# A change to a kernel

A Trainium2 kernel in Tile. Each change is traced through the code before it is run; then its result is given, and at the end why.

## The reference

~~~python
import numpy as np
import jax
import jax.numpy as jnp
def _softmax(x, axis=-1):
    return jax.nn.softmax(x, axis=axis)
def _gelu(x):
    return jax.nn.gelu(x, approximate=True)
def _silu(x):
    return jax.nn.silu(x)
def _sigmoid(x):
    return jax.nn.sigmoid(x)
def _layernorm(x, axis=-1, eps=1e-05):
    m = jnp.mean(x, axis=axis, keepdims=True)
    v = jnp.var(x, axis=axis, keepdims=True)
    return (x - m) / jnp.sqrt(v + eps)
def _scatter_add(tgt, idx, src, axis=0):
    return tgt.at[idx].add(src)
def _segment_sum(src, seg, n):
    return jax.ops.segment_sum(src, seg, n)
kernel_name = 'mk_sandwich_d1_jaxref_r4_2d3a0d'
def setup_inputs(seed: int=0):
    np.random.seed(seed)
    _w = jnp.asarray
    def _L0_attn_setup():
        import jax, jax.numpy as jnp
        import numpy as np
        D_MODEL = 512
        NHEAD = 16
        HEAD_DIM = D_MODEL // NHEAD
        B, L = (4, 1024)
        LN_EPS = 1e-05
        def _decay_lambda(beta):
            tiny = jnp.finfo(jnp.float32).tiny
            return jnp.clip(1.0 - jnp.power(2.0, -beta), tiny, 1.0 - 1e-09)
        def _retention_scan(v, lam):
            v_t = jnp.moveaxis(v, 1, 0)
            lam_b = lam[None, :, None]
            def step(state, vt):
                state = lam_b * state + vt
                return (state, state)
            init = jnp.zeros_like(v_t[0])
            _, out = jax.lax.scan(step, init, v_t)
            return jnp.moveaxis(out, 0, 1)
        def _layernorm(y, gamma, beta):
            mu = jnp.mean(y, axis=-1, keepdims=True)
            var = jnp.mean(jnp.square(y - mu), axis=-1, keepdims=True)
            return (y - mu) * jax.lax.rsqrt(var + LN_EPS) * gamma + beta
        key = jax.random.key(seed)
        ks = jax.random.split(key, 8)
        s = 1.0 / np.sqrt(D_MODEL)
        x = jax.random.normal(ks[0], (B, L, D_MODEL), dtype=jnp.float32)
        Wq = jax.random.uniform(ks[1], (D_MODEL, D_MODEL), jnp.float32, -s, s)
        Wv = jax.random.uniform(ks[2], (D_MODEL, D_MODEL), jnp.float32, -s, s)
        Wo = jax.random.uniform(ks[3], (D_MODEL, D_MODEL), jnp.float32, -s, s)
        Wg = jax.random.uniform(ks[4], (D_MODEL, D_MODEL), jnp.float32, -s, s)
        ln_gamma = jnp.ones((D_MODEL,), jnp.float32)
        ln_beta = jnp.zeros((D_MODEL,), jnp.float32)
        beta = 5.0 + 1.0 * (jnp.arange(NHEAD, dtype=jnp.float32) / float(NHEAD))
        return {'x': x, 'Wq': Wq, 'Wv': Wv, 'Wo': Wo, 'Wg': Wg, 'ln_gamma': ln_gamma, 'ln_beta': ln_beta, 'beta': beta}
    _L0_attn_in = _L0_attn_setup()
    def _L0_ffn_setup():
        import jax, jax.numpy as jnp
        import numpy as np
        B, S, H, I = (1, 64, 512, 1536)
        def _quantized_matmul(x, w, scale):
            wq = w.astype(jnp.float8_e4m3fn).astype(x.dtype)
            y = jnp.einsum('bsi,io->bso', x, wq)
            return y * scale
        key = jax.random.key(seed)
        ks = jax.random.split(key, 7)
        return {'x': jax.random.normal(ks[0], (B, S, H), dtype=jnp.float32), 'gate_w': jax.random.normal(ks[1], (H, I), dtype=jnp.float32) * 0.02, 'up_w': jax.random.normal(ks[2], (H, I), dtype=jnp.float32) * 0.02, 'down_w': jax.random.normal(ks[3], (I, H), dtype=jnp.float32) * 0.02, 'gate_scale': jax.random.uniform(ks[4], (I,), dtype=jnp.float32, minval=0.5, maxval=1.5), 'up_scale': jax.random.uniform(ks[5], (I,), dtype=jnp.float32, minval=0.5, maxval=1.5), 'down_scale': jax.random.uniform(ks[6], (H,), dtype=jnp.float32, minval=0.5, maxval=1.5)}
    _L0_ffn_in = _L0_ffn_setup()
    _d = {'L0_attn_x': _L0_attn_in['x'], 'L0_attn_Wq': _L0_attn_in['Wq'], 'L0_attn_Wv': _L0_attn_in['Wv'], 'L0_attn_Wo': _L0_attn_in['Wo'], 'L0_attn_Wg': _L0_attn_in['Wg'], 'L0_attn_ln_gamma': _L0_attn_in['ln_gamma'], 'L0_attn_ln_beta': _L0_attn_in['ln_beta'], 'L0_attn_beta': _L0_attn_in['beta'], 'L0_ffn_gate_w': _L0_ffn_in['gate_w'], 'L0_ffn_up_w': _L0_ffn_in['up_w'], 'L0_ffn_down_w': _L0_ffn_in['down_w'], 'L0_ffn_gate_scale': _L0_ffn_in['gate_scale'], 'L0_ffn_up_scale': _L0_ffn_in['up_scale'], 'L0_ffn_down_scale': _L0_ffn_in['down_scale']}
    _x0 = _d['L0_attn_x']
    _d['L0_attn_x'] = jax.random.normal(jax.random.fold_in(jax.random.key(seed), 1), (4, 1024, 512), dtype=_x0.dtype)
    del _x0
    return _d
def reference(L0_attn_x, L0_attn_Wq, L0_attn_Wv, L0_attn_Wo, L0_attn_Wg, L0_attn_ln_gamma, L0_attn_ln_beta, L0_attn_beta, L0_ffn_gate_w, L0_ffn_up_w, L0_ffn_down_w, L0_ffn_gate_scale, L0_ffn_up_scale, L0_ffn_down_scale):
    def _L0_attn_ref(x, Wq, Wv, Wo, Wg, ln_gamma, ln_beta, beta):
        import jax, jax.numpy as jnp
        import numpy as np
        D_MODEL = 512
        NHEAD = 16
        HEAD_DIM = D_MODEL // NHEAD
        B, L = (4, 1024)
        LN_EPS = 1e-05
        def _decay_lambda(beta):
            tiny = jnp.finfo(jnp.float32).tiny
            return jnp.clip(1.0 - jnp.power(2.0, -beta), tiny, 1.0 - 1e-09)
        def _retention_scan(v, lam):
            v_t = jnp.moveaxis(v, 1, 0)
            lam_b = lam[None, :, None]
            def step(state, vt):
                state = lam_b * state + vt
                return (state, state)
            init = jnp.zeros_like(v_t[0])
            _, out = jax.lax.scan(step, init, v_t)
            return jnp.moveaxis(out, 0, 1)
        def _layernorm(y, gamma, beta):
            mu = jnp.mean(y, axis=-1, keepdims=True)
            var = jnp.mean(jnp.square(y - mu), axis=-1, keepdims=True)
            return (y - mu) * jax.lax.rsqrt(var + LN_EPS) * gamma + beta
        Bsz, Ls, D = x.shape
        lam = _decay_lambda(beta)
        q = (x @ Wq.T).reshape(Bsz, Ls, NHEAD, HEAD_DIM)
        v = (x @ Wv.T).reshape(Bsz, Ls, NHEAD, HEAD_DIM)
        ret = _retention_scan(v, lam)
        out = (q * ret).reshape(Bsz, Ls, D)
        out = _layernorm(out, ln_gamma, ln_beta)
        g = jax.nn.silu(x @ Wg.T)
        out = out * g
        return out @ Wo.T
    def _L0_ffn_ref(x, gate_w, up_w, down_w, gate_scale, up_scale, down_scale):
        import jax, jax.numpy as jnp
        import numpy as np
        B, S, H, I = (1, 64, 512, 1536)
        def _quantized_matmul(x, w, scale):
            wq = w.astype(jnp.float8_e4m3fn).astype(x.dtype)
            y = jnp.einsum('bsi,io->bso', x, wq)
            return y * scale
        gate = jax.nn.silu(_quantized_matmul(x, gate_w, gate_scale))
        up = _quantized_matmul(x, up_w, up_scale)
        fuse = gate * up
        return _quantized_matmul(fuse, down_w, down_scale)
    x = L0_attn_x
    x = x + _layernorm(_L0_attn_ref(_layernorm(x, axis=-1), L0_attn_Wq, L0_attn_Wv, L0_attn_Wo, L0_attn_Wg, L0_attn_ln_gamma, L0_attn_ln_beta, L0_attn_beta), axis=-1)
    x = x + _layernorm(_L0_ffn_ref(_layernorm(x, axis=-1), L0_ffn_gate_w, L0_ffn_up_w, L0_ffn_down_w, L0_ffn_gate_scale, L0_ffn_up_scale, L0_ffn_down_scale), axis=-1)
    return x
~~~

## The kernel

This version passes the check below.

~~~python
import math
from contextlib import ExitStack
import concourse.bass as bass
import concourse.tile as tile
from concourse import mybir
from concourse.bass import ds, ts
from concourse.masks import make_identity
from concourse._compat import with_exitstack
F32 = mybir.dt.float32
I32 = mybir.dt.int32
F32R = mybir.dt.float32r
F8 = mybir.dt.float8e4
AF = mybir.ActivationFunctionType
ALU = mybir.AluOpType
P = 128
EPS = 1e-5
TINY = 2.0**-126
@with_exitstack
def retention_ffn_sandwich(
    ctx: ExitStack,
    tc: tile.TileContext,
    x: bass.AP,
    wqT: bass.AP,
    wvT: bass.AP,
    woT: bass.AP,
    wgT: bass.AP,
    gamma: bass.AP,
    lnb: bass.AP,
    beta: bass.AP,
    gate_w: bass.AP,
    up_w: bass.AP,
    down_w: bass.AP,
    gate_s: bass.AP,
    up_s: bass.AP,
    down_s: bass.AP,
    out: bass.AP,
    seq: int,
):
    nc = tc.nc
    NT, D = x.shape
    I = gate_w.shape[1]
    NC = D // P
    NI = I // P
    TB = 512
    NS = TB // P
    NB = NT // TB
    const = ctx.enter_context(tc.tile_pool(name="const", bufs=1))
    wpool = ctx.enter_context(tc.tile_pool(name="weights", bufs=1))
    xpool = ctx.enter_context(tc.tile_pool(name="x", bufs=2 * NS))
    big = ctx.enter_context(tc.tile_pool(name="big", bufs=1))
    work = ctx.enter_context(tc.tile_pool(name="work", bufs=2))
    small = ctx.enter_context(tc.tile_pool(name="small", bufs=3))
    dram = ctx.enter_context(tc.tile_pool(name="dram", bufs=2 * NS, space=bass.MemoryType.DRAM))
    ps_a = ctx.enter_context(tc.tile_pool(name="ps_a", bufs=2, space=bass.MemoryType.PSUM))
    ps_f = ctx.enter_context(tc.tile_pool(name="ps_f", bufs=2, space=bass.MemoryType.PSUM))
    ps_d = ctx.enter_context(tc.tile_pool(name="ps_d", bufs=1, space=bass.MemoryType.PSUM))
    class InOrder:
        def __init__(self, engine):
            self.engine = engine
        def __getattr__(self, name):
            op = getattr(self.engine, name)
            return lambda *args, **kwargs: tc.keep_in_program_order(op(*args, **kwargs))
    pe, dve, act, pool, sp = (
        InOrder(e) for e in (nc.tensor, nc.vector, nc.scalar, nc.gpsimd, nc.sync)
    )
    def load_x(t, s, queues):
        xt = xpool.tile([P, D], F32, tag="x", name=f"x_{t}_{s}")
        w = D // len(queues)
        for h, queue in enumerate(queues):
            queue.dma_start(xt[:, ts(h, w)], x[ds(t * TB + s * P, P), ts(h, w)])
        return xt
    x_first = [load_x(0, s, [sp, act]) for s in range(NS)]
    def load_const(src, cols, name):
        t = const.tile([P, cols], F32, tag=name, name=name)
        act.dma_start(t, src)
        return t
    def load_square(src, name):
        w = wpool.tile([P, NC, D], F32, tag=name, name=name)
        v = src.rearrange("(c p) f -> p c f", p=P)
        for h in range(2):
            sp.dma_start(w[:, 2 * h : 2 * h + 2, :], v[:, 2 * h : 2 * h + 2, :])
        return w
    beta_sb = load_const(beta, NC, "beta_sb")
    wv_sb = load_square(wvT, "wv_sb")
    wq_sb = load_square(wqT, "wq_sb")
    gamma_sb = load_const(gamma, NC, "gamma_sb")
    lnb_sb = load_const(lnb, NC, "lnb_sb")
    gs_sb = load_const(gate_s, NI, "gs_sb")
    us_sb = load_const(up_s, NI, "us_sb")
    ds_sb = load_const(down_s.to_broadcast([P, D]), D, "ds_sb")
    gate_sb = wpool.tile([P, NC, I], F32R, tag="gate_sb", name="gate_sb")
    up_sb = wpool.tile([P, NC, I], F32R, tag="up_sb", name="up_sb")
    down_sb = wpool.tile([P, NI, D], F32R, tag="down_sb", name="down_sb")
    gate_v = gate_w.rearrange("(c p) f -> p c f", p=P)
    up_v = up_w.rearrange("(c p) f -> p c f", p=P)
    down_v = down_w.rearrange("(c p) f -> p c f", p=P)
    PW = 2 * NC * P
    pieces = []
    for h in range(NI // 2):
        pieces += [
            (gate_sb[:, :, ts(h, 2 * P)], gate_v[:, :, ts(h, 2 * P)]),
            (up_sb[:, :, ts(h, 2 * P)], up_v[:, :, ts(h, 2 * P)]),
            (down_sb[:, ts(h, 2), :], down_v[:, ts(h, 2), :]),
        ]
    ident = const.tile([P, P], F32, tag="ident", name="ident")
    make_identity(nc, ident)
    mean_w = const.tile([P, P], F32, tag="mean_w", name="mean_w")
    dve.memset(mean_w, 1.0 / D)
    eps_sb = const.tile([P, 1], F32, tag="eps_sb", name="eps_sb")
    dve.memset(eps_sb, EPS)
    neg_low = const.tile([P, 1], F32, tag="neg_low", name="neg_low")
    dve.memset(neg_low, -(2.0**-6))
    low_unit = const.tile([P, 1], F32, tag="low_unit", name="low_unit")
    dve.memset(low_unit, 1.5 * 2.0**14)
    neg_max = const.tile([P, 1], F32, tag="neg_max", name="neg_max")
    dve.memset(neg_max, -448.0)
    nhalf = const.tile([P, NS], F32, tag="nhalf", name="nhalf")
    dve.memset(nhalf, -0.5)
    carry = const.tile([P, NC], F32, tag="carry", name="carry")
    NF = 2 * NI
    over = const.tile([P, NF], F32, tag="over", name="over")
    lam = const.tile([P, NC], F32, tag="lam", name="lam")
    def decay():
        act.activation(lam, beta_sb, AF.Exp, scale=-math.log(2.0))
        dve.tensor_scalar(lam, lam, -1.0, 1.0, ALU.mult, ALU.add)
        dve.tensor_scalar(lam, lam, TINY, 1.0, ALU.max, ALU.min)
    def scratch(n):
        t = big.tile([P, 4, PW], F32, tag="x1n", name=f"scr_{n}", bufs=2)
        return [(t[:, 2 * j, :], t[:, 2 * j + 1, :]) for j in range(2)]
    s0, s1 = scratch(0), scratch(1)
    NFIRST = 8
    places = [(s0, s1)[n % 2][n // 2 % 2] for n in range(NFIRST)]
    places += [s1[n % 2] for n in range(len(pieces) - NFIRST)]
    freed_by = [
        max((m for m in range(n) if places[m] is places[n]), default=None)
        for n in range(len(pieces))
    ]
    def as_dst(z, n):
        return z.rearrange("p (a b) -> p a b", a=pieces[n][0].shape[1])
    def load_piece(n):
        sp.dma_start(as_dst(places[n][0], n), pieces[n][1])
    def round_weights():
        def unit(n):
            w, c = places[n]
            dve.tensor_scalar(c.bitcast(I32), w.bitcast(I32), 0x7F800000, None, ALU.bitwise_and)
            act.activation(c, c, AF.Relu, bias=neg_low)
            act.activation(c, c, AF.Identity, scale=1.5 * 2.0**20, bias=low_unit)
        def finish(n):
            w, c = places[n]
            dve.tensor_tensor(w, w, c, ALU.add)
            yield
            dve.tensor_tensor(pieces[n][0], as_dst(w, n), as_dst(c, n), ALU.subtract)
            for m in range(n + 1, len(pieces)):
                if freed_by[m] == n:
                    load_piece(m)
            yield
        unit(0)
        yield
        for n in range(len(pieces)):
            early = n + 1 < NFIRST
            if not early:
                yield from finish(n)
            if n + 1 < len(pieces):
                unit(n + 1)
                yield
            if early:
                yield from finish(n)
    rounding = round_weights()
    def rounds(n):
        for _ in range(n):
            next(rounding, None)
    def find_over():
        k = 0
        for j in range(4):
            for w in (gate_sb, up_sb, down_sb):
                v = w[:, ts(j, NI // 4), :] if w is down_sb else w[:, :, ts(j, I // 4)]
                for sign in (1.0, -1.0):
                    seen = work.tile(list(v.shape), F8, tag="tok", name=f"seen_{k}", bufs=4)
                    act.activation(
                        seen, v.bitcast(F32), AF.Relu, bias=neg_max, scale=sign,
                        accum_out=over[:, k : k + 1], saturate=False,
                    )
                    k += 1
                    yield
    search = find_over()
    def pass_over():
        total = small.tile([P, 1], F32, tag="total", name="total", bufs=1)
        dve.reduce_sum(total, over, mybir.AxisListType.X)
        po = ps_tile("over_all")
        pe.matmul(po[:, :1], mean_w, total, start=True, stop=True)
        dve.tensor_scalar(total, po[:, :1], 3e38, 3e38, ALU.mult, ALU.mult)
        dve.tensor_scalar(total, total, 0.0, None, ALU.mult)
        dve.tensor_scalar(ds_sb, ds_sb, total, None, ALU.add)
    def stats(src, mv):
        st = small.tile([P, 6], F32, tag="st", name="st")
        dve.bn_stats(st, src)
        dve.bn_aggr(mv, st)
    def rstd_in_place(var, n):
        pool.tensor_scalar(var, var, EPS, 1.0, ALU.add, ALU.mult)
        pool.tensor_tensor(var, var, nhalf[:, :n], ALU.pow)
    def moments(src):
        mv = small.tile([P, 2], F32, tag="mv", name="mv")
        stats(src, mv)
        rstd_in_place(mv[:, 1:2], 1)
        return mv
    def center_scale(dst, src, mv):
        dve.tensor_scalar(dst, src, mv[:, 0:1], mv[:, 1:2], ALU.subtract, ALU.mult)
    def project(po, w, col, parts):
        for c in range(NC):
            for h, part in enumerate(parts):
                pe.matmul(
                    po, w[:, c, ts(col, P)], part[:, c, :],
                    start=(c == 0 and h == 0), stop=(c == NC - 1 and h == len(parts) - 1),
                )
    def ps_tile(name):
        return ps_a.tile([P, TB], F32, tag="pa", name=name)
    def turn(src, name):
        pt = ps_a.tile([P, NC, P], F32, tag="pa", name=name)
        for c in range(NC):
            pe.transpose(pt[:, c, :], src[:, ts(c, P)], ident)
        return pt
    class Retention:
        def __init__(self, t, xt=None):
            self.t = t
            self.xt = xt or [load_x(t, s, [sp]) for s in range(NS)]
            self.mv = small.tile([P, NS, 2], F32, tag="mv4", name=f"mv4_{t}", bufs=2)
            self.pv, self.pq, self.ret, self.g = {}, {}, {}, {}
            self.po, self.mvo, self.x1n, self.kept = {}, {}, {}, {}
        def stats(self, s):
            stats(self.xt[s], self.mv[:, s, :])
        def rstd(self, s=None):
            if s is None:
                rstd_in_place(self.mv[:, :, 1], NS)
            else:
                rstd_in_place(self.mv[:, s, 1:2], 1)
        def new_xnT(self):
            self.xnT = big.tile([P, NC, TB], F32, tag="xnT", name=f"xnT_{self.t}")
        def norm_x(self, s):
            tag, bufs = ("tok", 4) if self.t < 2 else ("xn", 2)
            xn = work.tile([P, D], F32, tag=tag, name=f"xn_{self.t}_{s}", bufs=bufs)
            center_scale(xn, self.xt[s], self.mv[:, s, :])
            self.x1n[s] = xn
        def turn_x(self, s):
            act.copy(self.xnT[:, :, ts(s, P)], turn(self.x1n.pop(s), f"ptx_{self.t}_{s}"))
        def v(self, c):
            self.pv[c] = ps_tile(f"pv_{self.t}_{c}")
            project(self.pv[c], wv_sb, c, [self.xnT])
        def scan(self, c):
            home = big if self.t == 1 and c > 1 else work
            tag, bufs = ("fuse", 3) if home is big else ("ret", 2)
            self.ret[c] = ret = home.tile([P, TB], F32, tag=tag, name=f"ret_{self.t}_{c}", bufs=bufs)
            first = (self.t * TB) % seq == 0
            dve.tensor_tensor_scan(
                ret,
                lam[:, c : c + 1].to_broadcast([P, TB]),
                self.pv.pop(c),
                0.0 if first else carry[:, c : c + 1],
                ALU.mult,
                ALU.add,
            )
            dve.tensor_copy(carry[:, c : c + 1], ret[:, TB - 1 : TB])
        def q(self, c):
            self.pq[c] = ps_tile(f"pq_{self.t}_{c}")
            project(self.pq[c], wq_sb, c, [self.xnT])
        def y_of(self, c):
            if c == 0:
                self.y = big.tile([P, NC, TB], F32, tag="y", name=f"y_{self.t}")
                self.sum = work.tile([P, TB], F32, tag="rstd", name=f"ysum_{self.t}", bufs=1)
            y = self.y
            dve.tensor_tensor(y[:, c, :], self.pq.pop(c), self.ret.pop(c), ALU.mult)
            if c == 1:
                pool.tensor_tensor(self.sum, y[:, 0, :], y[:, 1, :], ALU.add)
            elif c > 1:
                pool.tensor_tensor(self.sum, self.sum, y[:, c, :], ALU.add)
        def mean(self):
            self.mu = ps_tile(f"mu_{self.t}")
            pe.matmul(self.mu, mean_w, self.sum, start=True, stop=True)
        def center(self):
            y = self.y
            self.sum = work.tile([P, TB], F32, tag="rstd", name=f"sqsum_{self.t}", bufs=1)
            for c in range(NC):
                dve.tensor_tensor(y[:, c, :], y[:, c, :], self.mu, ALU.subtract)
                if c == 0:
                    act.activation(self.sum, y[:, 0, :], AF.Square)
                else:
                    sq = work.tile([P, TB], F32, tag="ret", name=f"sq_{self.t}_{c}")
                    act.activation(sq, y[:, c, :], AF.Square)
                    pool.tensor_tensor(self.sum, self.sum, sq, ALU.add)
        def var(self):
            var = ps_tile(f"var_{self.t}")
            pe.matmul(var, mean_w, self.sum, start=True, stop=True)
            self.sum = work.tile([P, TB], F32, tag="rstd", name=f"rstd_{self.t}", bufs=1)
            act.activation(self.sum, var, AF.Sqrt, bias=eps_sb)
        def rstd_y(self):
            dve.reciprocal(self.sum, self.sum)
        def g_of(self, c):
            pg = ps_tile(f"pg_{self.t}_{c}")
            project(pg, wg_sb, c, [self.xnT])
            self.g[c] = work.tile([P, TB], F32, tag="sg", name=f"g_{self.t}_{c}", bufs=3)
            act.activation(self.g[c], pg, AF.Silu)
        def z(self, c):
            y = self.y
            dve.scalar_tensor_tensor(
                y[:, c, :], y[:, c, :], gamma_sb[:, c : c + 1], self.sum, ALU.mult, ALU.mult
            )
            dve.scalar_tensor_tensor(
                y[:, c, :], y[:, c, :], lnb_sb[:, c : c + 1], self.g.pop(c), ALU.add, ALU.mult
            )
        def o(self, s):
            self.po[s] = ps_tile(f"po_{self.t}_{s}")
            for c in range(NC):
                pe.matmul(
                    self.po[s], self.y[:, c, ts(s, P)], wo_sb[:, c, :],
                    start=(c == 0), stop=(c == NC - 1),
                )
        def o_moments(self, s):
            self.mvo[s] = moments(self.po[s])
        def x1_of(self, s):
            self.x1n[s] = work.tile([P, D], F32, tag="tok", name=f"x1n_{self.t}_{s}", bufs=4)
            center_scale(self.x1n[s], self.po.pop(s), self.mvo[s])
            pool.tensor_tensor(self.xt[s], self.xt[s], self.x1n[s], ALU.add)
            self.kept[s] = dram.tile([P, D], F32, tag="kept", name=f"kept_{self.t}_{s}")
            sp.dma_start(self.kept[s], self.xt[s])
        def x1_moments(self, s):
            self.mvo[s] = moments(self.xt[s])
        def x1n_of(self, s):
            center_scale(self.x1n[s], self.xt[s], self.mvo.pop(s))
        def turn_x1n(self, s):
            if s == 0:
                self.x1nT = big.tile(
                    [P, 2, NC, TB], F32R, tag="x1n", name=f"x1nT_{self.t}", bufs=2
                )
                self.pt = {}
            self.pt[s] = turn(self.x1n.pop(s), f"pt1_{self.t}_{s}")
            act.copy(self.x1nT[:, 0, :, ts(s, P)], self.pt[s])
        def rest_of(self, s):
            hi, lo = self.x1nT[:, 0, :, ts(s, P)], self.x1nT[:, 1, :, ts(s, P)]
            dve.tensor_tensor(lo, self.pt.pop(s), hi, ALU.subtract)
    class Ffn:
        def __init__(self, a):
            self.t, self.kept = a.t, a.kept
            self.parts = [a.x1nT[:, 0, :, :], a.x1nT[:, 1, :, :]]
            self.f, self.g = {}, {}
        def gate(self, i):
            pg = ps_f.tile([P, TB], F32, tag="pf", name=f"pfg_{self.t}_{i}")
            project(pg, gate_sb, i, self.parts)
            self.g[i] = work.tile([P, TB], F32, tag="sg", name=f"gate_{self.t}_{i}", bufs=3)
            act.activation(self.g[i], pg, AF.Silu, scale=gs_sb[:, i : i + 1])
        def up(self, i):
            self.pu = ps_f.tile([P, TB], F32, tag="pf", name=f"pfu_{self.t}_{i}")
            project(self.pu, up_sb, i, self.parts)
        def fuse(self, i):
            g = self.g[i]
            dve.scalar_tensor_tensor(g, self.pu, us_sb[:, i : i + 1], g, ALU.mult, ALU.mult)
            f = big.tile([P, 2, TB], F32R, tag="fuse", name=f"fuse_{self.t}_{i}", bufs=3)
            act.copy(f[:, 0, :], g)
            self.f[i] = f
        def rest(self, i):
            f = self.f[i]
            dve.tensor_tensor(f[:, 1, :], self.g.pop(i), f[:, 0, :], ALU.subtract)
        def sums(self):
            self.pds = [
                ps_d.tile([P, D], F32, tag=f"pd{s}", name=f"pd_{self.t}_{s}") for s in range(NS)
            ]
        def down(self, i, tokens=None):
            f = self.f[i]
            for s in range(NS) if tokens is None else tokens:
                for h in range(2):
                    pe.matmul(
                        self.pds[s], f[:, h, ts(s, P)], down_sb[:, i, :],
                        start=(i == 0 and h == 0), stop=(i == NI - 1 and h == 1),
                    )
        def fetch(self):
            self.x1 = []
            for s in range(NS):
                x1 = xpool.tile([P, D], F32, tag="x", name=f"x1_{self.t}_{s}")
                sp.dma_start(x1, self.kept[s])
                self.x1.append(x1)
            self.d = [None] * NS
            self.mv = small.tile([P, NS, 2], F32, tag="mv4", name=f"mvd_{self.t}", bufs=2)
        def scale(self, s):
            self.d[s] = work.tile([P, D], F32, tag="tok", name=f"d_{self.t}_{s}", bufs=4)
            dve.tensor_tensor(self.d[s], self.pds[s], ds_sb, ALU.mult)
        def stats(self, s):
            stats(self.d[s], self.mv[:, s, :])
        def rstd(self, s=None):
            if s is None:
                rstd_in_place(self.mv[:, :, 1], NS)
            else:
                rstd_in_place(self.mv[:, s, 1:2], 1)
        def norm(self, s):
            center_scale(self.d[s], self.d[s], self.mv[:, s, :])
        def shift(self, s):
            mean, rstd = self.mv[:, s, 0:1], self.mv[:, s, 1:2]
            pool.tensor_scalar(mean, mean, -1.0, 1.0, ALU.mult, ALU.mult)
            pool.tensor_tensor(mean, mean, rstd, ALU.mult)
            act.activation(self.d[s], self.d[s], AF.Identity, bias=mean, scale=rstd)
        def add(self, s, engine=pool):
            engine.tensor_tensor(self.d[s], self.d[s], self.x1[s], ALU.add)
            sp.dma_start(out[ds(self.t * TB + s * P, P), :], self.d[s])
    def warm(n):
        for _ in range(n):
            pe.matmul(idle, mean_w, mean_w, start=True, stop=True)
    idle = ps_f.tile([P, P], F32, tag="pf", name="idle")
    for n in range(4):
        load_piece(n)
    wg_sb = load_square(wgT, "wg_sb")
    a = Retention(0, x_first)
    a.new_xnT()
    warm(14)
    a.stats(0)
    a.rstd(0)
    for s in range(NS):
        if s + 1 < NS:
            a.stats(s + 1)
            a.rstd(s + 1)
        a.norm_x(s)
        a.turn_x(s)
        warm(2)
    decay()
    b = Retention(1)
    wo_sb = load_square(woT, "wo_sb")
    for c in range(NC):
        a.v(c)
        a.scan(c)
        rounds((1, 2, 2, 2)[c])
        a.q(c)
        a.y_of(c)
        rounds((3, 3, 3, 0)[c])
    a.g_of(0)
    a.mean()
    for s in range(NS):
        b.stats(s)
    b.rstd()
    a.center()
    a.g_of(1)
    a.g_of(2)
    a.var()
    rounds(4)
    for s in range(NS):
        b.norm_x(s)
    rounds(2)
    a.rstd_y()
    a.g_of(3)
    b.new_xnT()
    for s in range(NS):
        b.turn_x(s)
    a.z(0)
    a.z(1)
    b.v(0)
    b.scan(0)
    a.z(2)
    a.z(3)
    b.v(1)
    b.scan(1)
    b.v(2)
    rounds(1)
    b.scan(2)
    a.o(0)
    rounds(2)
    a.o_moments(0)
    rounds(1)
    a.x1_of(0)
    b.v(3)
    b.scan(3)
    a.o(1)
    a.x1_moments(0)
    a.o_moments(1)
    a.x1n_of(0)
    a.x1_of(1)
    rounds(1)
    a.o(2)
    a.x1_moments(1)
    a.turn_x1n(0)
    a.o_moments(2)
    a.x1n_of(1)
    a.x1_of(2)
    a.rest_of(0)
    a.o(3)
    a.x1_moments(2)
    a.turn_x1n(1)
    a.o_moments(3)
    a.x1n_of(2)
    a.x1_of(3)
    a.rest_of(1)
    b.q(0)
    a.x1_moments(3)
    a.turn_x1n(2)
    b.y_of(0)
    a.x1n_of(3)
    a.rest_of(2)
    b.q(1)
    a.turn_x1n(3)
    b.y_of(1)
    a.rest_of(3)
    rounds(2)
    l = None
    for t in range(NB):
        f, n = Ffn(a), None
        for i in range(NI):
            (f if i else l).rest((i - 1) % NI) if i or l else None
            if t == 0:
                rounds(3)
            if l and i == 0:
                l.fetch()
            if l and i == 2:
                for s in range(NS):
                    l.scale(s)
            if l and i == 3:
                l.norm(0)
                l.add(0)
                l.norm(1)
                l.add(1)
            if n and i == 7:
                n.stats(2)
                n.stats(3)
                n.rstd()
                n.new_xnT()
            if b and i == 5:
                b.z(0)
            if b and i >= 9:
                b.rest_of(i - 9)
            if b and i >= 8:
                b.x1_moments(i - 8)
            f.gate(i)
            if 2 <= t * NI + i < NI + 2:
                next(search)
            if b and t == 0 and i < 2:
                b.q(i + 2)
                b.y_of(i + 2)
            if b and t > 0 and i < 3:
                b.v(i + 1)
                b.scan(i + 1)
            if l and i == 2:
                l.stats(0)
                l.stats(1)
            if b and i == 3:
                b.mean()
                b.center()
                b.g_of(0)
            if b and i == 4:
                b.var()
                b.g_of(1)
                b.rstd_y()
            if b and i == 5:
                b.g_of(2)
                b.z(1)
            if b and i == 6:
                b.g_of(3)
                b.z(2)
            if b and 7 <= i <= 10:
                b.o(i - 7)
            if b and i >= 8:
                b.x1n_of(i - 8)
            if b and 7 <= i <= 10:
                b.o_moments(i - 7)
            if n and i == 11:
                n.v(0)
                n.scan(0)
            if b and i >= 8:
                b.turn_x1n(i - 8)
            f.up(i)
            f.fuse(i)
            if 2 <= t * NI + i < NI + 2:
                next(search)
            if l and i == 2:
                l.stats(2)
                l.stats(3)
                l.rstd()
            if l and i == 3:
                l.norm(2)
                l.add(2)
                l.norm(3)
                l.add(3)
            if b and t > 0 and i < 3:
                b.q(i + 1)
                b.y_of(i + 1)
            if b and i == 6:
                b.z(3)
            if n and i == 6:
                n.stats(0)
                n.stats(1)
            if b and 7 <= i <= 10:
                b.x1_of(i - 7)
            if n and 7 <= i <= 10:
                n.norm_x(i - 7)
            if b and i == 11:
                b.rest_of(3)
            if n and i == 11:
                n.q(0)
                n.y_of(0)
            if i >= 2:
                if i == 2:
                    f.sums()
                if b or i < NI - 1:
                    f.down(i - 2)
            elif l:
                l.down(NI - 2 + i)
            if n and 7 <= i <= 10:
                n.turn_x(i - 7)
            if b and i == 5 and t + 2 < NB:
                n = Retention(t + 2)
            if t == 1 and i == 1:
                pass_over()
        l, a, b = f, b, n
    l.fetch()
    l.rest(NI - 1)
    half = NS // 2
    for i in (NI - 3, NI - 2):
        l.down(i, range(half))
    for s in range(half):
        l.down(NI - 1, [s])
    for s in range(half, NS):
        for i in (NI - 3, NI - 2, NI - 1):
            l.down(i, [s])
    for s in range(NS):
        l.scale(s)
        l.stats(s)
        l.rstd(s)
        if s:
            l.shift(s - 1)
            l.add(s - 1)
    l.shift(NS - 1)
    l.add(NS - 1, dve)
def kernel(**inputs):
    import numpy as _np
    import concourse.bacc as _bacc
    from concourse.bass_utils import run_bass_kernel_spmd as _run
    def given(name):
        return _np.asarray(inputs[name])
    def by_partition(a):
        return a.reshape(-1, P).T
    x = given("L0_attn_x")
    B, L, D = x.shape
    beta = given("L0_attn_beta")
    laid = {
        "x": x.reshape(B * L, D),
        "wqT": given("L0_attn_Wq").T,
        "wvT": given("L0_attn_Wv").T,
        "woT": given("L0_attn_Wo").T,
        "wgT": given("L0_attn_Wg").T,
        "gamma": by_partition(given("L0_attn_ln_gamma")),
        "lnb": by_partition(given("L0_attn_ln_beta")),
        "beta": by_partition(_np.repeat(beta, D // beta.shape[0])),
        "gate_w": given("L0_ffn_gate_w"),
        "up_w": given("L0_ffn_up_w"),
        "down_w": given("L0_ffn_down_w"),
        "gate_s": by_partition(given("L0_ffn_gate_scale")),
        "up_s": by_partition(given("L0_ffn_up_scale")),
        "down_s": given("L0_ffn_down_scale").reshape(1, D),
    }
    nc = _bacc.Bacc("TRN2", target_bir_lowering=False, num_devices=1)
    arrays, args = {}, []
    for name, a in laid.items():
        a = _np.ascontiguousarray(a)
        arrays[f"in_{name}"] = a
        args.append(nc.dram_tensor(f"in_{name}", a.shape, mybir.dt.from_np(a.dtype), kind="ExternalInput").ap())
    out = nc.dram_tensor("out_0", (B * L, D), F32, kind="ExternalOutput").ap()
    with tile.TileContext(nc) as tc:
        retention_ffn_sandwich(tc, *args, out, L)
    r = _run(nc, [arrays], core_ids=[0])
    return r.results[0]["out_0"].reshape(B, L, D)
~~~

## The check

Each version is built for the chip and then run in the instruction-level simulator with its race detector on. The run must end, and the outputs must be finite and agree with the reference within bounds. A version can fail by a data race, a semaphore race, a deadlock, NaN or inf, wrong values, a read of memory that it has not written, or a refusal by the build. The simulator fills memory that was never written with NaN and refuses most reads of bytes that still belong to an earlier tile. Tile gives a tile its slot at its first write; tiles of one tag take their slots in the order in which the code first writes them, while other ready work may be reordered; a deadlock over slots is found when the kernel is built.

## Change 1, to the kernel above

~~~diff
--- before.py
+++ after.py
@@ -143,8 +143,7 @@
         def unit(n):
             w, c = places[n]
             dve.tensor_scalar(c.bitcast(I32), w.bitcast(I32), 0x7F800000, None, ALU.bitwise_and)
-            act.activation(c, c, AF.Relu, bias=neg_low)
-            act.activation(c, c, AF.Identity, scale=1.5 * 2.0**20, bias=low_unit)
+            open_units.append(c)
         def finish(n):
             w, c = places[n]
             dve.tensor_tensor(w, w, c, ALU.add)
@@ -165,10 +164,18 @@
                 yield
             if early:
                 yield from finish(n)
+    open_units = []
     rounding = round_weights()
-    def rounds(n):
+    def units():
+        while open_units:
+            c = open_units.pop(0)
+            act.activation(c, c, AF.Relu, bias=neg_low)
+            act.activation(c, c, AF.Identity, scale=1.5 * 2.0**20, bias=low_unit)
+    def rounds(n, now=True):
         for _ in range(n):
             next(rounding, None)
+            if now:
+                units()
     def find_over():
         k = 0
         for j in range(4):
@@ -500,7 +507,7 @@
         for i in range(NI):
             (f if i else l).rest((i - 1) % NI) if i or l else None
             if t == 0:
-                rounds(3)
+                rounds(3, now=False)
             if l and i == 0:
                 l.fetch()
             if l and i == 2:
@@ -523,6 +530,7 @@
             if b and i >= 8:
                 b.x1_moments(i - 8)
             f.gate(i)
+            units()
             if 2 <= t * NI + i < NI + 2:
                 next(search)
             if b and t == 0 and i < 2:
~~~

### Trace

1. Hunks in order.
 - `unit(n)`: the DVE mask into `c` stays. The two ACT operations on `c` go, and `open_units.append(c)` replaces them. The buffers are quarters of the scratch tiles, tag `x1n`.
 - New list `open_units`, new function `units()` that issues the two activations, and `rounds(n, now=True)` that calls it after every generator step.
 - FFN loop at `t == 0`: `rounds(3, now=False)`.
 - `units()` after `f.gate(i)`, on every trip. No pool, bank or shape changes.

2. Names. `open_units = []` is bound before `rounding = round_weights()`, and the generator body runs only at the first `next`, so the closure finds it. `units` is defined before `rounds` is first called. With `now=True` each step is followed by both activations, in the old Relu, Identity order. Calls before the FFN loop therefore keep mask, Relu, Identity, add. This part closes.

3. Does any `rounds(3, now=False)` contain `unit(n)` and then the add of the same `n`? The generator steps have to be counted. `I` = 1536, so `NI` = 12 and there are 6 * 3 = 18 pieces. Step 1 is `unit(0)`. For n = 0..6 (`early`): `unit(n+1)` is step 3n+2, the add 3n+3, the subtract 3n+4. So `unit(7)` is 20 and the subtract of 6 is 22. From n = 7 on, `finish(n)` comes first: add 3n+2, subtract 3n+3, `unit(n+1)` 3n+4.

4. Steps consumed before the loop: the `c` loop gives 1+2+2+2 = 7 and 3+3+3+0 = 9, together 16. Then `rounds(4)` makes 20, `rounds(2)` 22, `rounds(1)` 23, `rounds(2)` 25, `rounds(1)` 26, `rounds(1)` 27, and the final `rounds(2)` 29. Step 28 is `unit(9)`, flushed at once; step 29 is the add of 9.

5. First trip, i = 0: step 30 subtracts piece 9, step 31 is `unit(10)`, step 32 is the add of piece 10. `units()` runs only after `f.gate(0)`. So `dve.tensor_tensor(w, w, c, ALU.add)` is written before the activations and reads the bare mask 2^e. Dependencies follow written order, so this is ordered but stale arithmetic, not a race. After `gate(0)`, `c` becomes 1.5 * 2^20 * max(2^e - 2^-6, 0) + 24576. At i = 1, step 33 stores w + 2^e - c, which is about -24576 or lower.

6. Middle trip i = 4: steps 42, 43, 44 are subtract 13, `unit(14)`, add 14; same phase. Last such trip i = 7: steps 51, 52, 53 are subtract 16, `unit(17)`, add 17. i = 8 spends step 54 on the subtract and exhausts the generator. Pieces 10 to 17 are all spoiled.

7. Is the result merely finite and wrong? `find_over` tests every quarter after it is written: 24 `next(search)` calls over trips 2 to 13, and `v` covers gate, up and down. Quarter j = 2 starts at k = 12, on trip 8; up piece 10 (columns 768 to 1023) was stored on trip 1. With `scale=-1.0` and `bias=neg_max` the Relu yields about 24576 - 448 = 24128, so `accum_out` is positive. The Trainium skill's page on ScalarE activation tables says the accumulator adds the fp32 results, so the F8 output does not hide it.

8. `pass_over` runs at t = 1, i = 1, after both searches of trip 13. `total` is large and positive, `mean_w` keeps it positive, times 3e38 twice gives inf, then `dve.tensor_scalar(total, total, 0.0, None, ALU.mult)` gives NaN. `ds_sb` becomes NaN by the add, and `l.scale(s)` first uses it at t = 1, i = 2, so all output blocks take NaN.

9. Remaining places. Slots: `x1nT_1` replaces a scratch tile at its first write, in `turn_x1n(0)` on trip 8, after step 54 and with `open_units` empty; no late access to an old tile. Later `units()` calls find an empty list. ACT and DVE accesses to `c` remain tracked by Tile, so no unordered pair or cycle appears.

10. Forecast: the add before its unit is certain on every schedule. It makes weights near -24576, and the kernel's own check for values above 448 turns that into inf and NaN before any output is finished. NaN outranks plain wrong values.

Verdict before the run: it produces NaN or inf (chance of passing: 2 in 100).

### Result

The version produced NaN or inf.

~~~text
NonfiniteError: total_1463 has 128 nonfinite elements, 100%
~~~

## Trying a fix

Steps 5 and 8 found this: `rounds(3, now=False)` adds bare masks before `units()`. The message's `total_1463` names the [P, 1] tile of `pass_over`: all 128 elements, 100%, are nonfinite, as the two 3e38 factors make them. The trip's third generator step must follow `units()`.

~~~diff
--- before.py
+++ after.py
@@ -508,5 +508,5 @@
             (f if i else l).rest((i - 1) % NI) if i or l else None
             if t == 0:
-                rounds(3, now=False)
+                rounds(2, now=False)
             if l and i == 0:
                 l.fetch()
@@ -532,4 +532,6 @@
             f.gate(i)
             units()
+            if t == 0:
+                rounds(1)
             if 2 <= t * NI + i < NI + 2:
                 next(search)
~~~

On trips 0 to 7, subtract and mask now precede `f.gate(i)`, both activations follow it, and then comes the add. Step 54 still subtracts piece 17 on trip 8, before `x1nT_1` is written, so stores, loads and scratch releases keep their places. The new DVE wait on ACT behind the gate's Silu needs only work written earlier, so it closes no cycle. No space changes; a second hidden fault is the small risk left. Chance of passing: 95 in 100.

The patched version passed the check.

The pass confirms that the add of pieces 10 to 17 belongs after `units()`; the patched version was not run on a chip. The patch cures the fault: both activations still follow `f.gate(i)`, and no part of the deferral is taken back. What it gives up is the written place of the add ahead of the gate on trips 0 to 7. The run did not test the two hunks apart.

## Why change 1 failed

The rule that decides the case is that Tile's dependencies follow the written order, so the add of a piece must be written after both activations on its `c`. Before the change `unit(n)` issued them itself, right after the mask, so no grouping of generator steps could put the add first. A chip would be harmed too, because the wrong arithmetic is in the program itself (not run).

The trace in hindsight. Steps 4 and 5 decided it; their sum of 29 consumed steps holds on recount. So do the middle trip (42, 43, 44), the last such trip (51, 52, 53), the 24 searches ending at t = 1, i = 1, and 24128.

The message fits steps 7 and 8 as far as the inf stage; the NaN spread into `ds_sb` and the outputs was not reached in the report. Step 9's slot and ordering reasoning stands in the patched version too, with its last subtract, step 54, still on trip 8. The passing run showed no second fault.

To carry over. When part of a generator's work is deferred to a flush outside it, count the steps consumed before the loop and check that no batch between flushes holds both a unit and the add that uses it.
